# Attention with shared key/value head, null key, output norm and residual

A Trainium2 kernel in Tile, and a series of changes to it. Each change is traced through the code, then its result is given.

The kernel normalises 64 batches of 128 tokens, projects queries, keys and values, applies causal and masked attention with a null key, projects the result, normalises again and adds the residual. TensorE writes projections, scores and outputs into PSUM; VectorE and ScalarE evacuate them, and GpSimd does subtractions, powers and softmax scaling. Batches go in groups of four and then in pairs. Queries of group 0 come from plain products and seven-product sums, and the main loop shown uses the seven-product form. Buffers are tagged tiles, many with `bufs=1`, and the tracked reads and writes of each tile order the engines.

## The inputs

The reference program's inputs, by name, type and shape:

~~~text
x: float32 [64, 128, 512]
fside_16xSxS_0: float32 [16, 128, 128]
cond_64: float32 [64, 64]
mask_BxS_bk0: bool [64, 128]
L0_cond_g_in: float32 [512]
L0_cond_null_attn_bias: float32 [16]
L0_cond_Wq: float32 [512, 1024]
L0_cond_Wkv: float32 [512, 128]
L0_cond_Wo: float32 [1024, 512]
L0_cond_g_out: float32 [512]
~~~

## The kernel

This version passes the check below. Parts that the changes do not touch are left out, as marked.

~~~python
from contextlib import ExitStack
import concourse.bass as bass
import concourse.tile as tile
from concourse import mybir
from concourse.masks import make_identity
from concourse._compat import with_exitstack
FP = mybir.dt.float32
U8 = mybir.dt.uint8
AF = mybir.ActivationFunctionType
ALU = mybir.AluOpType
AX = mybir.AxisListType
PSUM = bass.MemoryType.PSUM
@with_exitstack
def kernel_body(
    ctx: ExitStack,
    tc: tile.TileContext,
    x: bass.AP,
    attn_bias: bass.AP,
    cond: bass.AP,
    mask: bass.AP,
    g_in: bass.AP,
    null_bias: bass.AP,
# ... lines 23 to 27 left out
):
    nc = tc.nc
    B, N, DIM = x.shape
    H = attn_bias.shape[0]
    DH = w_kv.shape[1] // 2
    P = 128
    KC = DIM // P
    NC = H // 2
    HC = NC // 2
    GB = 4
    NG = B // GB
    TOK = GB * N
    KVN = 2 * DH
    Q = 32
    NQ = P // Q
    NF = NC // 2
    R8 = 2 * NF
    NL = DH
    ROW = 1 + NL + N + 1
    LK, UK = slice(1, 1 + NL), slice(1 + NL, 1 + NL + N)
    assert NQ == GB and NQ == KC
    PLACE = 0, 1, 3, 2
    EPS = 1e-5
    NEG = -1.0e38
    XB = 4
    assert N == P and DH == 64 and TOK == 512
    ctx.enter_context(tc.manual_schedule())
    const = ctx.enter_context(tc.tile_pool(name="const", bufs=1))
    ps_s = ctx.enter_context(tc.tile_pool(name="ps_s", bufs=1, space=PSUM))
    ps_q = ctx.enter_context(tc.tile_pool(name="ps_q", bufs=1, space=PSUM))
    ps_y = ctx.enter_context(tc.tile_pool(name="ps_y", bufs=1, space=PSUM))
    ps_two = ctx.enter_context(tc.tile_pool(name="ps_w", bufs=1, space=PSUM))
    class Turns:
        last = 1
        def tile(self, shape, dtype, tag, name, again=False):
            if not again:
                self.last = 1 - self.last
            return ps_two.tile(shape, dtype, tag=f"{tag}{self.last}", name=name)
    ps_w = Turns()
    xp = ctx.enter_context(tc.tile_pool(name="xp", bufs=XB))
    rp = ctx.enter_context(tc.tile_pool(name="rp", bufs=2))
    xs, res, m8s = {}, {}, {}
    mms, wishes, done = [], [], {}
    def matmul(*args, free=False, **kw):
        mms.append([nc.tensor.matmul(*args, **kw).ins, free])
    def ahead(*keys):
        for key in keys:
            wishes.extend((len(mms), i) for i in done.get(key, ()))
    def waits_ahead():
# ... lines 77 to 79 left out
        for n, producer in wishes:
# ... lines 81 to 83 left out
            tc.add_manual_dep(
                mms[n - 1][0], producer.name, sync, reason="a later matmul's operand"
            )
    def load_x(m, queue=nc.sync):
        g, t = divmod(m, GB)
        pool, tag = (rp, "res") if m in (XB + 1, XB + 2) else (xp, "x")
        xs[m] = wM if m == XB else pool.tile([P, DIM], FP, tag=tag, name=f"x_{m}")
# ... lines 91 to 96 left out
    def load_res(b):
        pool, tag = (rp, "res")
        if b >= B - 5:
            pool, tag = (gp, "xT") if b == B - 1 else (xp, "x")
        res[b] = pool.tile([P, DIM], FP, tag=tag, name=f"res_{b}")
        nc.sync.dma_start(out=res[b], in_=x[b])
    gp = ctx.enter_context(tc.tile_pool(name="gp", bufs=2))
    def load_mask(g):
        m8s[g] = gp.tile([P, TOK], U8, tag="m8", name=f"m8_{g}", bufs=1)
        nc.sync.dma_start(
            out=m8s[g],
            in_=mask[g * GB : (g + 1) * GB].rearrange("b n -> (b n)").partition_broadcast(P),
        )
    wq = const.tile([P, KC, H * DH], FP, name="wq")
    gin = const.tile([P, KC], FP, name="gin")
    gin8 = const.tile([P, KC], FP, name="gin8")
    wkv = const.tile([P, KC, KVN], FP, name="wkv")
    nkv = const.tile([P, 1], FP, name="nkv")
    nbp = const.tile([P, R8], FP, name="nbp")
    nv2 = const.tile([P, 1], FP, name="nv2")
    nbh = const.tile([P, H], FP, name="nbh")
    biasp = const.tile([P, R8, ROW], FP, name="biasp")
    wo = const.tile([P, NC, DIM], FP, name="wo")
    gob = const.tile([P, DIM], FP, name="gob")
    wq_r = w_q.rearrange("(kc p) f -> p kc f", p=P)
    firsts = slice(0, H * DH // 2), slice(H * DH // 2, H * DH)
    def load_wq(queue, kc, half):
        queue.dma_start(
            out=wq[:, kc, firsts[half]], in_=wq_r[:, kc, firsts[half]]
        )
    wM = const.tile([P, DIM], FP, name="wM")
    wR = const.tile([P, 2, P], FP, name="wR")
# ... lines 129 to 147 left out
    def load_null_value():
        for r in range(2):
            nc.sync.dma_start(
                out=nv2[r * DH : (r + 1) * DH, :], in_=cond[1].unsqueeze(1)
            )
# ... lines 153 to 163 left out
    def causal(u):
        for rows, keys, base in (
            (slice(u * DH, (u + 1) * DH), LK, 0),
            (slice(u * DH, u * DH + Q), UK, N - Q),
            (slice(u * DH + Q, (u + 1) * DH), UK, N - 2 * Q),
        ):
            nc.gpsimd.affine_select(
                biasp[rows, :, keys],
                biasp[rows, :, keys],
                pattern=[[0, R8], [-1, keys.stop - keys.start]],
                compare_op=ALU.is_ge,
                fill=NEG,
                base=base,
                channel_multiplier=1,
            )
    def null_shift(u):
        rows = slice(u * DH, (u + 1) * DH)
        nc.vector.tensor_copy(
            nbp[rows].rearrange("p (r f) -> p r f", r=2),
            nbh[rows, u * R8 : (u + 1) * R8].rearrange("p (f r) -> p r f", r=2),
        )
        nc.vector.tensor_tensor(
            biasp[rows, :, 1 : ROW - 1],
            biasp[rows, :, 1 : ROW - 1],
            nbp[rows].unsqueeze(2).broadcast_to([DH, R8, NL + N]),
            ALU.subtract,
        )
    def load_late():
        load_mask(1)
        nc.sync.dma_start(out=wo, in_=w_o.rearrange("(c p) e -> p c e", p=P))
        nc.sync.dma_start(out=gob, in_=g_out.partition_broadcast(P))
    make_identity(nc, ident)
    nhalf = const.tile([P, 1], FP, name="nhalf")
    nc.gpsimd.memset(nhalf, -0.5)
    neg = const.tile([P, 1], FP, name="neg")
# ... lines 199 to 201 left out
    warm = const.tile([P, 1], FP, name="warm")
    nc.scalar.activation(warm, nhalf, AF.Exp)
    mneg = const.tile([P, GB, ROW], FP, name="mneg")
    nc.gpsimd.memset(mneg[:, :, 0 : ROW : ROW - 1], 0.0)
    sp = ctx.enter_context(tc.tile_pool(name="sp", bufs=2))
    bp = ctx.enter_context(tc.tile_pool(name="bp", bufs=2))
    hp = ctx.enter_context(tc.tile_pool(name="hp", bufs=2))
    small = ctx.enter_context(tc.tile_pool(name="small", bufs=4))
    dp = ctx.enter_context(tc.tile_pool(name="dp", bufs=2, space=bass.MemoryType.DRAM))
    xT, qT, vr = {}, {}, {}
    stats = {}
    def norm_sums(m):
        st = small.tile([P, 6], FP, tag="st", name=f"st_{m}")
        nc.vector.bn_stats(st, xs[m])
        stats[m] = st
    def norm_stats(m):
        if m not in stats:
            norm_sums(m)
        st = stats.pop(m)
        mv = small.tile([P, 2], FP, tag="mv", name=f"mv_{m}")
        nc.vector.bn_aggr(mv, st)
        rstd = small.tile([P, 1], FP, tag="rstd", name=f"rstd_{m}")
        nc.vector.tensor_scalar(rstd, mv[:, 1:2], EPS, None, ALU.add)
        nc.gpsimd.tensor_tensor(rstd, rstd, nhalf, ALU.pow)
        stats[m] = mv, rstd
    def two_stats(tiles, name):
        mv = small.tile([P, 2, 2], FP, tag=f"mv{name}", name=f"mv{name}")
        rstd = small.tile([P, 2], FP, tag=f"rs{name}", name=f"rs{name}")
        sts = []
        for t in tiles:
            st = small.tile([P, 6], FP, tag="st", name="st")
# ... lines 233 to 239 left out
    def two_nmr(mv, rstd, name):
        nmr = small.tile([P, 2], FP, tag=f"nm{name}", name=f"nm{name}")
# ... lines 242 to 252 left out
    def norm_nmr(m):
        mv, rstd = stats[m]
        nmr = small.tile([P, 1], FP, tag="nmr", name=f"nmr_{m}")
        nc.vector.tensor_scalar(nmr, mv[:, 0:1], rstd, -1.0, ALU.mult, ALU.mult)
        xnmr[m] = nmr
    def norm_apply(m):
        if m >= GB and m not in xnmr:
            norm_nmr(m)
        if m in stats:
            mv, rstd = stats.pop(m)
        if isinstance(xnmr.get(m), tuple):
            xnmr[m], rstd = xnmr[m]
        xm = xs[m]
        if m < GB:
            nc.vector.tensor_scalar(
                xm, xm, mv[:, 0:1], rstd, ALU.subtract, ALU.mult
            )
        else:
            nc.scalar.activation(
                xm, xm, AF.Identity, bias=xnmr.pop(m), scale=rstd
            )
    def norm_T(m):
        g, t = divmod(m, GB)
        if t == 0:
            xT[g] = gp.tile([P, GB, KC, N], FP, tag="xT", name=f"xT_{g}")
        xh = xs.pop(m)
        pt = ps_w.tile([P, KC, P], FP, tag="w", name=f"pxT_{m}")
        for kc in range(KC):
            nc.tensor.transpose(pt[:, kc, :], xh[:, kc * P : (kc + 1) * P], ident)
        for at, to, n in ((0, 0, 2), (3, 2, 1), (2, 3, 1)):
            nc.scalar.copy(
                xT[g][:, t, :, to * Q : (to + n) * Q], pt[:, :, at * Q : (at + n) * Q]
            )
    xbs = {}
    def tokens_T(m):
        g, t = divmod(m, GB)
        if t == 0:
            xbs[g] = hp.tile([P, NQ, KC, NQ, Q], FP, tag="xb", name=f"xb_{g}", bufs=1)
        nc.vector.transpose(
            xbs[g][:, :, :, PLACE[t], :].rearrange("p j c q -> p c j q"),
            xs.pop(m).rearrange("p (c j k) -> p c j k", c=KC, k=Q),
        )
    xds = {}
    def tokens_out(g):
        xds[g] = dp.tile([P, NQ, KC * NQ * Q], FP, tag="xd", name=f"xd_{g}")
        nc.sync.dma_start(
            out=xds[g], in_=xbs.pop(g).rearrange("p j c t q -> p j (c t q)")
        )
    def tokens_in(g):
        xT[g] = gp.tile([P, GB, KC, N], FP, tag="xT", name=f"xT_{g}")
# ... lines 303 to 310 left out
    K_ROWS, V_ROWS = slice(0, DH), slice(DH, P)
    kT = hp.tile([P, NQ, GB, Q], FP, tag="kT", name="kT", bufs=1)
    vTs = {}
    def kv_pair(m, room=None):
        g, t = divmod(m, GB)
        if room is None:
            two = ps_s.tile([P, 2, DIM], FP, tag="s", name=f"pkv_{m}")
            pkv = two[:, 0, 0 : 2 * N]
        else:
            pool, tag = room
            pkv = pool.tile([P, 2 * N], FP, tag=tag, name=f"pkv_{m}")
        for kc in range(KC):
            matmul(
                pkv,
                wkv[:, kc, :],
                xT[g][:, t : t + 2, kc, :],
                start=(kc == 0),
                stop=(kc == KC - 1),
                free=kc > 0,
            )
        return pkv
    def null_negative():
        nc.vector.tensor_scalar(nkv[K_ROWS], nkv[K_ROWS], -1.0, None, ALU.mult)
    def kv_pair_out(m, pkv):
        g, t = divmod(m, GB)
        if t == 0:
            vTs[g] = hp.tile([P, GB, N], FP, tag="kv", name=f"vT_{g}", bufs=1)
        two = slice(t, t + 2)
        nc.vector.tensor_scalar(
            vTs[g][V_ROWS, two],
            pkv[V_ROWS].rearrange("p (t n) -> p t n", t=2),
            nkv[V_ROWS],
            None,
            ALU.subtract,
        )
        src = pkv[K_ROWS].rearrange("p (t i q) -> p t i q", t=2, i=NQ)
        out = kT[K_ROWS, :, two].rearrange("p i t q -> p t i q")
        for at, to, n in ((0, 0, 2), (3, 2, 1), (2, 3, 1)):
            nc.scalar.activation(
                out[:, :, to : to + n],
                src[:, :, at : at + n],
                AF.Identity,
                bias=nkv[K_ROWS],
            )
        done["k", m // 2] = [
            nc.sync.dma_start(out=kT[V_ROWS, :, two], in_=kT[K_ROWS, :, two]).ins
        ]
    def values_T(g):
        vb = hp.tile([P, GB * NQ, Q], FP, tag="vb", name=f"vb_{g}", bufs=1)
        nc.vector.transpose(
            vb[V_ROWS], vTs[g][V_ROWS].rearrange("p t (j q) -> p (t j) q", q=Q)
        )
        vd = dp.tile([Q, GB * NQ, DH], FP, tag="vd", name=f"vd_{g}")
        for at in range(0, DH, Q):
            nc.sync.dma_start(
                out=vd[:, :, at : at + Q], in_=vb[DH + at : DH + at + Q]
            )
        vr[g] = hp.tile([P, GB, NQ, DH], FP, tag="vr", name=f"vr_{g}")
        done["v", g] = []
        for s in range(NQ):
            move = nc.sync.dma_start(
                out=vr[g][s * Q : (s + 1) * Q].rearrange("p t j d -> p (t j) d"),
                in_=vd,
            )
            done["v", g].append(move.ins)
    HK, HT, HF = KC // 2, TOK // 2, H * DH // 2
    lo_k, hi_k = slice(0, HK), slice(HK, KC)
    lo_t, hi_t = slice(0, HT), slice(HT, TOK)
    wS = const.tile([P, 3, HK, HF], FP, name="wS")
    a11, a12 = wq[:, lo_k, 0:HF], wq[:, hi_k, 0:HF]
    a21, a22 = wq[:, lo_k, HF:], wq[:, hi_k, HF:]
    s1, s2, s4 = (wS[:, i] for i in range(3))
    s3 = a21
    xS, prod = {}, {}
    q_tags = {}
    def q_tiles(g, j, tags):
        for h, tag in enumerate(tags):
            qT[g, j, h] = gp.tile(
                [P, 2, GB // 2, 2, 2, DH], FP, tag=tag, name=f"qT_{g}_{j}_{h}", bufs=1
            )
            q_tags[g, j, h] = tag
    def q_next(g, h):
        q_tiles(g, h, [q_tags[g - 1, j, h] for j in range(2)])
    def q_part(g, c, h):
        f = c % NF
        return qT[g, f // 2, h][:, f % 2, :, :, c // NF, :]
    def q_whole(g, j, u, h):
        return qT[g, j, h][:, :, :, :, u, :]
    def q_room(c, h):
        if c == 0 and h == 0:
            for j in range(2):
                q_tiles(0, j, [f"q{2 * j + i}" for i in range(2)])
        return ps_q.tile([P, 2, N], FP, tag="ac"[c % 2], name=f"pq_{c}_{h}")
    def q_mm(pq, c, h, t=slice(0, 2)):
        two = slice(2 * h + t.start, 2 * h + t.stop)
        for kc in (0, 3, 2, 1):
            nc.tensor.matmul(
                pq[:, t],
                wq[:, kc, c * P : (c + 1) * P],
                xT[0][:, two, kc, :],
                start=(kc == 0),
                stop=(kc == 1),
            )
    def q_copy(pq, c, h):
        nc.scalar.copy(
            q_part(0, c, h), pq.rearrange("p t (h i) -> p t h i", h=2)
        )
    def q_half(c, h):
        pq = q_room(c, h)
        q_mm(pq, c, h)
        q_copy(pq, c, h)
    def q_batches(cs):
        pqs = [q_room(c, 0) for c in cs]
        for t in range(2):
            for pq, c in zip(pqs, cs):
                q_mm(pq, c, 0, slice(t, t + 1))
        for pq, c in zip(pqs, cs):
            q_copy(pq, c, 0)
    def pair_sums():
        lo, hi = xT[0][:, 2], xT[0][:, 3]
        b11, b12, b21, b22 = lo[:, lo_k], hi[:, lo_k], lo[:, hi_k], hi[:, hi_k]
        two = [
            gp.tile([P, 2, HK, N], FP, tag=tag, name=f"xP_{tag}", bufs=1)
            for tag in ("xI2", "xI3")
        ]
        t1, t2, t3, t4 = (t[:, i] for t in two for i in range(2))
        for o, p, m in (
            (t1, b12, b11),
            (t2, b22, t1),
            (t3, b22, b12),
            (t4, b21, t2),
        ):
            nc.gpsimd.tensor_tensor(o, p, m, ALU.subtract)
        pair_x.update({1: b11, 2: b21, 3: b22, 4: t4, 5: t1, 6: t2, 7: t3})
    pair_x = {}
    def pair_product(k, pool, tag, start=True):
        if start:
            prod["p" + tag] = pool.tile([P, NF, N], FP, tag=tag, name=f"pp{k}")
        w = {1: a11, 2: a12, 3: s4, 4: a22, 5: s1, 6: s2, 7: s3}[k]
        for f in range(NF):
            for kc in range(HK):
                first = start and f == 0 and kc == 0
                nc.tensor.matmul(
                    prod["p" + tag][:, f],
                    w[:, kc, f * P : (f + 1) * P],
                    pair_x[k][:, kc],
                    start=first,
                    stop=(kc == HK - 1),
                    skip_group_check=not (start and f == 0),
                )
    PAIR_KEPT = {"p1": (0, 0), "u2": (0, 1), "u3": (1, 0)}
    def pair_place(j, u, t):
        return qT[0, j, 1][:, :, t, :, u, :]
    def pair_source(tag, j):
        return prod["p" + tag][:, 2 * j : 2 * j + 2].rearrange(
            "p f (i d) -> p f i d", d=DH
        )
    def pair_keep(tag, name=None):
        u, t = PAIR_KEPT[name] if name else (1, 0)
        for j in range(2):
            nc.scalar.copy(pair_place(j, u, t), pair_source(tag, j))
    def pair_out(u, t, tag, name):
        for j in range(2):
            nc.vector.tensor_tensor(
                pair_place(j, u, t),
                pair_source(tag, j),
                pair_place(j, *PAIR_KEPT[name]),
                ALU.add,
            )
    def weight_sum(k):
        o, p, m, op = {
            1: (s1, a21, a22, ALU.add),
            2: (s2, s1, a11, ALU.subtract),
            4: (s4, a12, s2, ALU.subtract),
            3: (s3, a11, a21, ALU.subtract),
        }[k]
        nc.vector.tensor_tensor(o, p, m, op)
    def token_sum(g, k):
        xS[g, k] = gp.tile([P, GB // 2, HK, N], FP, tag=f"xS{k}", name=f"xS{k}_{g}", bufs=1)
        lo, hi = xT[g][:, 0 : GB // 2], xT[g][:, GB // 2 :]
        b11, b12 = lo[:, :, lo_k], hi[:, :, lo_k]
        b21, b22 = lo[:, :, hi_k], hi[:, :, hi_k]
        p, m = {
            1: (b12, b11),
            2: (b22, xS.get((g, 1))),
            3: (b22, b12),
            4: (b21, xS.get((g, 2))),
        }[k]
        done["x", g, k] = [nc.gpsimd.tensor_tensor(xS[g, k], p, m, ALU.subtract).ins]
    def product(g, f, k, pool, tag, start=True):
        if start:
            prod[tag] = pool.tile([P, HT], FP, tag=tag, name=f"p{tag}_{g}_{f}_{k}")
        w, t = operands(g, k)
        for kc in range(HK):
            matmul(
                prod[tag],
                w[:, kc, f * P : (f + 1) * P],
                t[:, :, kc, :],
                start=(start and kc == 0),
                stop=(kc == HK - 1),
                skip_group_check=not start,
                free=kc > 0,
            )
    def operands(g, k):
        lo, hi = xT[g][:, 0 : GB // 2], xT[g][:, GB // 2 :]
        t1, t2, t3, t4 = (xS.get((g, i)) for i in range(1, 5))
        return {
            1: (a11, lo[:, :, lo_k]),
            2: (a12, lo[:, :, hi_k]),
            3: (s4, hi[:, :, hi_k]),
            4: (a22, t4),
            5: (s1, t1),
            6: (s2, t2),
            7: (s3, t3),
        }[k]
    KEPT = {"p1": (0, 0), "u2": (0, 1), "u3": (HC, 0)}
    def keep(tag, g, f, name):
        u, h = KEPT[name]
        nc.scalar.copy(
            q_part(g, u + f, h), prod[tag].rearrange("p (t h i) -> p t h i", t=2, h=2)
        )
    def q_out(g, c, h, tag, name=None):
        o = q_part(g, c, h)
        p = prod[tag].rearrange("p (t h i) -> p t h i", t=2, h=2)
        if name is None:
            nc.scalar.copy(o, p)
        else:
            u, k = KEPT[name]
            nc.vector.tensor_tensor(o, p, q_part(g, u + c % NF, k), ALU.add)
    def product_two(g, j, k, pool, tag, start=True):
        if start:
            prod[tag] = pool.tile([P, 2, HT], FP, tag=tag, name=f"p{tag}_{g}_{j}_{k}")
        w, t = operands(g, k)
        for i in range(2):
            f = 2 * j + i
            for kc in range(HK):
                first = start and i == 0 and kc == 0
                matmul(
                    prod[tag][:, i],
                    w[:, kc, f * P : (f + 1) * P],
                    t[:, :, kc, :],
                    start=first,
                    stop=(kc == HK - 1),
                    skip_group_check=not (start and i == 0),
                    free=i + kc > 0,
                )
    def keep_two(tag, g, j, name):
        u, h = KEPT[name]
        nc.scalar.copy(
            q_whole(g, j, u // HC, h).rearrange("p f t h i -> p (f t h) i"),
            prod[tag].rearrange("p f (n i) -> p (f n) i", i=DH),
        )
    def q_out_two(g, j, u, h, tag, name):
        v, k = KEPT[name]
        nc.vector.tensor_tensor(
            q_whole(g, j, u, h).rearrange("p f t h i -> p (f t h) i"),
            prod[tag].rearrange("p f (n i) -> p (f n) i", i=DH),
            q_whole(g, j, v // HC, k).rearrange("p f t h i -> p (f t h) i"),
            ALU.add,
        )
    def quarters(w):
        v = w.rearrange("p k (h f m) -> p k f h m", h=2, f=2)
        return v[:, 0, 0], v[:, 1, 0], v[:, 0, 1], v[:, 1, 1]
    wL = const.tile([P, 3, 2, P], FP, name="wL")
    wN = const.tile([P, 3, 2, P], FP, name="wN")
    v12 = wM.rearrange("p (i h m) -> p i h m", i=2, h=2)
    ROOMS = {
# ... lines 578 to 595 left out
    def token_sums_inner(g, k):
# ... lines 597 to 603 left out
        x = gp.tile([P, n, N], FP, tag=f"xI{k}", name=f"xI{k}_{g}", bufs=1)
        if n == 4:
            t1, t3, t2, t4 = (x[:, i] for i in range(4))
            sums = ((x[:, 0:2], b[:, 1], b[:, :, 0]),)
        else:
            t1, t2, t4 = (x[:, i] for i in range(3))
            t3 = b12
            sums = (t1, b12, b11), (t3, b22, b12)
        inner_x[k, g] = {1: b11, 2: b21, 3: b22, 4: t4, 5: t1, 6: t2, 7: t3}
        for o, p, m in (*sums, (t2, b22, t1), (t4, b21, t2)):
            last = nc.gpsimd.tensor_tensor(o, p, m, ALU.subtract)
        done["inner", g, k] = [last.ins]
    A2, A1, A0 = range(3)
    def inner_room(k, g, h):
        if k < 4:
            inner[k] = ps_w.tile([P, 4, N], FP, "w", f"pi{k}_{g}_{h}", again=(k == 3))
        else:
            two = ps_s.tile([P, 2, 4, N], FP, tag="s", name=f"pi4_{g}_{h}")
            inner[k] = two[:, 0]
    def inner_products(k, g, h, which):
        for i in which:
# ... lines 625 to 639 left out
    DEST = {2: (0, 0), 3: (0, 1), 4: (1, 0)}
# ... lines 641 to 658 left out
    def mask_neg(g):
        m8 = m8s.pop(g).rearrange("p (t j) -> p t j", t=GB)
        for keys, m in ((LK, m8[:, :, 0:NL]), (UK, m8)):
            nc.scalar.activation(
                mneg[:, :, keys], m, AF.Identity, bias=neg, scale=-NEG
            )
    def bias_add(b, parts=(slice(0, ROW),)):
        g, t = divmod(b, GB)
        if b < B - 1:
            S[b] = sp.tile([P, R8, ROW], FP, tag="s", name=f"s_{b}", bufs=3)
        else:
            S[b] = hp.tile([P, R8, ROW], FP, tag="xb", name=f"s_{b}", bufs=1)
# ... lines 671 to 679 left out
    KEYS = LK, UK
    WITH_NULL = slice(0, 1 + NL), slice(1 + NL, ROW)
    def rooms(b, hf, tiles):
        nk = N if hf == 1 else NL
        return [
            pool.tile([P, NF, nk], FP, tag=tag, name=f"sc_{b}_{hf}_{tag}")
            for pool, tag in tiles
        ]
    def scores(b, hf, tiles=None):
        g, t = divmod(b, GB)
        nk = N if hf == 1 else NL
        if tiles is None:
            whole = ps_s.tile([P, 2, NF * nk], FP, tag="s", name=f"ps_{b}_{hf}")
# ... lines 693 to 720 left out
    def scores_max(b, hf):
        if hf == 0:
            nmax[b] = small.tile([P, 2, R8], FP, tag="nmax", name=f"nmax_{b}")
        nc.vector.tensor_reduce(
            nmax[b][:, hf], S[b][:, :, WITH_NULL[hf]], AX.X, ALU.max, negate=True
        )
    def exps(b, hf, lo=0, hi=R8):
        if hf == 0 and lo == 0:
            rsum[b] = small.tile([P, 2, R8], FP, tag="rsum", name=f"rsum_{b}")
# ... lines 730 to 738 left out
    def exps_half(b, hf):
        exps(b, hf)
        rinv(b, hf)
        scale(b, hf)
    rinvs = {}
    def rinv(b, hf, lo=0, hi=R8):
        if lo == 0:
            rinvs[b, hf] = small.tile([P, R8], FP, tag="rinv", name=f"rinv_{b}_{hf}")
        nc.vector.reciprocal(rinvs[b, hf][:, lo:hi], rsum[b][:, hf, lo:hi])
    def scale(b, hf, lo=0, hi=R8):
        sv = S[b][:, lo:hi, KEYS[hf]]
        nc.gpsimd.tensor_tensor(
            sv,
            sv,
            rinvs[b, hf][:, lo:hi].unsqueeze(2).broadcast_to([P, hi - lo, sv.shape[2]]),
            ALU.mult,
        )
    oT, ys = {}, {}
    sbs = {}
    def blocks_T(b, lo=0, hi=R8):
        if lo == 0:
            sbs[b] = hp.tile([P, 6, R8, Q], FP, tag="sb", name=f"sb_{b}")
        nc.vector.transpose(
            sbs[b][:, :, lo:hi].rearrange("p j e q -> p e j q"),
            S[b][:, lo:hi, 1 : ROW - 1].rearrange("p e (j k) -> p e j k", k=Q),
        )
# ... lines 765 to 767 left out
    ):
        po = [
            pool.tile([P, 2, 2, NF, Q], FP, tag=tag, name=f"po_{p}_{s}")
# ... lines 771 to 775 left out
    def values_rooms_apart(p):
        shape = [P, 2, NF, Q]
        pos[p] = [
            pool.tile(shape, FP, tag=tag, name=f"po_{p}_{s}")
# ... lines 780 to 783 left out
        two = ps_s.tile([P, 2, DIM], FP, tag="s", name=f"po_{p + 1}_s")
        n = 2 * NF * Q
        inner = [
            two[:, i, 0:n].rearrange("p (s f q) -> p s f q", s=2, f=NF)
            for i in range(2)
        ]
        pos[p + 1] = [
            ps_q.tile(shape, FP, tag="a", name=f"po_{p + 1}_0"),
            inner[0],
            inner[1],
            ps_y.tile(shape, FP, tag="X", name=f"po_{p + 1}_3"),
        ]
    WIDE = (1, 3)
# ... lines 797 to 825 left out
    def result_room(p):
        o = bp.tile([P, 2, 2, NF, N], FP, tag="oT", name=f"oT_{p}", bufs=1)
        oT[p], oT[p + 1] = o[:, :, 0], o[:, :, 1]
        return o
    def add_null(to, src, by_vector):
        if by_vector:
            nc.vector.tensor_scalar(to, src, nv2, None, ALU.add)
        else:
            nc.scalar.activation(to, src, AF.Identity, bias=nv2)
    def values_out(p, po):
        o = result_room(p)
        for s in range(NQ):
            u, i = divmod(s, 2)
            to = o[:, u].rearrange("p b f (s q) -> p s (b f) q", q=Q)[
                :, i : 4 - i : 3 - 2 * i
            ]
            add_null(to, po[s].rearrange("p s b f q -> p s (b f) q"), False)
    def values_out_one(b, part=range(4)):
        for s in part:
            src = pos[b][s]
            u, i = divmod(s, 2)
            to = oT[b][:, u].rearrange("p f (s q) -> p s f q", q=Q)[
                :, i : 4 - i : 3 - 2 * i
            ]
            add_null(to, src, i)
    HE = DIM // 2
    P_LAST = B - 2
    lo_e, hi_e = slice(0, HE), slice(HE, DIM)
    lo_c, hi_c = slice(0, HC), slice(HC, NC)
    wT = const.tile([P, 3, HC, HE], FP, name="wT")
# ... lines 856 to 859 left out
    def out_weight_sum(k):
        p, m = ((e12, e11), (e22, sums_e[0]), (e22, e12), (e21, sums_e[1]))[k]
        nc.gpsimd.tensor_tensor(sums_e[k], p, m, ALU.subtract)
    def out_sum(p, k, eng=nc.gpsimd):
        h11, h12 = oT[p][:, 0], oT[p][:, 1]
        h21, h22 = oT[p + 1][:, 0], oT[p + 1][:, 1]
        if k == 0:
            yS[p] = bp.tile([P, HC, N], FP, tag="yS", name=f"yS_{p}", bufs=1)
# ... lines 868 to 874 left out
    def out_product(p, k, pool, tag, start=True):
        key = "y" + tag
        if start and pool is ps_s:
            two = ps_s.tile([P, 2, DIM], FP, tag="s", name=f"py_{p}_{k}_s")
            prod[key] = two[:, 0, 0:HE]
        elif start:
            prod[key] = pool.tile([P, HE], FP, tag=tag, name=f"py{tag}_{p}_{k}")
# ... lines 882 to 901 left out
    Y_KEPT = {"yp1": (0, 0), "yu2": (0, 1), "yp5": (1, 1)}
    def y_half(b, e):
        if b not in ys:
            if B - 6 <= b < B - 2:
                ys[b] = gp.tile(
                    [P, DIM], FP, tag=f"xS{b - B + 7}", name=f"y_{b}", bufs=1
                )
            elif b == B - 1:
                ys[b] = gp.tile([P, DIM], FP, tag="xT", name=f"y_{b}")
            else:
                ys[b] = hp.tile([P, DIM], FP, tag="y", name=f"y_{b}", bufs=3)
        return ys[b][:, lo_e if e == 0 else hi_e]
    def out_keep(p, tag, name):
        i, e = Y_KEPT[name]
        o = y_half(p + i, e)
        if name == "yu2":
            nc.vector.tensor_copy(o, prod["y" + tag])
        else:
            nc.scalar.copy(o, prod["y" + tag])
    def out_part(b, e, tag, add=True):
        o = y_half(b, e)
        if add:
            nc.vector.tensor_tensor(o, prod["y" + tag], o, ALU.add)
        else:
            nc.scalar.copy(o, prod["y" + tag])
    yn = {}
    def pair_stats(b):
        st = small.tile([P, 6], FP, tag="st", name=f"sto_{b}")
        nc.vector.bn_stats(st, ys[b])
        mv = small.tile([P, 2], FP, tag="mvo", name=f"mvo_{b}")
        nc.vector.bn_aggr(mv, st)
        rstd = small.tile([P, 1], FP, tag="rstdo", name=f"rstdo_{b}")
        nc.vector.tensor_scalar(rstd, mv[:, 1:2], EPS, None, ALU.add)
        yn[b] = mv, rstd
    def pair_pow(b):
        nc.gpsimd.tensor_tensor(yn[b][1], yn[b][1], nhalf, ALU.pow)
    nmrs = {}
    def pair_nmr(b):
        mv, rstd = yn.pop(b)
        nmr = small.tile([P, 1], FP, tag="nmro", name=f"nmro_{b}")
        nc.vector.tensor_scalar(nmr, mv[:, 0:1], rstd, -1.0, ALU.mult, ALU.mult)
        nmrs[b] = nmr, rstd
    def pair_norm(b, odd=(None, None)):
        nmr, rstd = nmrs.pop(b)
        pool, tag = odd if b % 2 else (ps_s, "s")
        yn[b] = pool.tile([P, DIM], FP, tag=tag, name=f"yn_{b}")
        nc.scalar.activation(yn[b], ys[b], AF.Identity, bias=nmr, scale=rstd)
    def pair_gain(b):
        nc.vector.tensor_tensor(yn[b], yn[b], gob, ALU.mult)
    def pair_residual(b):
        nc.vector.tensor_tensor(ys[b], yn.pop(b), res.pop(b), ALU.add)
    def store(b):
        nc.sync.dma_start(out=out[b], in_=ys.pop(b))
    SCALED = (0, 1), (2,)
    def weights_q(kc, half):
        w = wq[:, kc, firsts[half]]
        if kc not in SCALED[half]:
            nc.vector.tensor_scalar(w, w, gin8[:, kc : kc + 1], None, ALU.mult)
        else:
            nc.scalar.activation(w, w, AF.Copy, scale=gin8[:, kc : kc + 1])
    def weights_kv():
        nc.vector.tensor_tensor(
            wkv, wkv, gin.unsqueeze(2).broadcast_to([P, KC, KVN]), ALU.mult
        )
    PAIRS = B // 2
# ... lines 967 to 1071 left out
    def late_stats(b):
        st = small.tile([P, 6], FP, tag=f"lst{b}", name=f"lst_{b}", bufs=1)
        nc.vector.bn_stats(st, ys[b])
        mv = small.tile([P, 2], FP, tag=f"lmv{b}", name=f"lmv_{b}", bufs=1)
        nc.vector.bn_aggr(mv, st)
        rstd = small.tile([P, 1], FP, tag=f"lrs{b}", name=f"lrs_{b}", bufs=1)
        nc.vector.tensor_scalar(rstd, mv[:, 1:2], EPS, None, ALU.add)
        yn[b] = mv, rstd
    def late_nmr(b):
        mv, rstd = yn.pop(b)
        nmr = small.tile([P, 1], FP, tag=f"lnm{b}", name=f"lnm_{b}", bufs=1)
        nc.vector.tensor_scalar(nmr, mv[:, 0:1], rstd, -1.0, ALU.mult, ALU.mult)
        nmrs[b] = nmr, rstd
    def late_norm(b):
        nmr, rstd = nmrs.pop(b)
        nc.scalar.activation(ys[b], ys[b], AF.Identity, bias=nmr, scale=rstd)
    def late_gain(b, eng=nc.vector):
        eng.tensor_tensor(ys[b], ys[b], gob, ALU.mult)
    def late_residual(b, eng):
        eng.tensor_tensor(ys[b], ys[b], res.pop(b), ALU.add)
        store(b)
# ... lines 1093 to 1155 left out
    def body_last():
        p = B - 2
        y = p - 2
        st = [
            small.tile([P, 2, 6], FP, tag=f"stl{i}", name=f"stl{i}", bufs=1)
# ... lines 1161 to 1212 left out
    def late_first(b):
        nc.vector.scalar_tensor_tensor(
            ys[b], ys[b], yn[b][0][:, 0:1], gob, ALU.subtract, ALU.mult
        )
    def late_second(b):
        mv, rstd = yn.pop(b)
        nc.vector.scalar_tensor_tensor(
            ys[b], ys[b], rstd, res.pop(b), ALU.mult, ALU.add
        )
        store(b)
    def last_stats(b, st):
        mv = small.tile([P, 2], FP, tag="mvo", name=f"mvo_{b}")
        nc.vector.bn_aggr(mv, st)
        rstd = small.tile([P, 1], FP, tag="rstdo", name=f"rstdo_{b}")
        nc.vector.tensor_scalar(rstd, mv[:, 1:2], EPS, None, ALU.add)
        nc.gpsimd.tensor_tensor(rstd, rstd, nhalf, ALU.pow)
        return mv, rstd
# ... lines 1230 to 1411 left out
        out_sum(p, 0)
        if sums:
            token_sum(g, 4)
        out_product(p, 1, ps_y, "X")
        out_keep(p, "X", "yp1")
        out_sum(p, 1)
        out_sum(p, 2)
        exps(b, 0, 1, 4)
        if sums:
            ahead(("x", g, 2))
        product_two(g, h, 6, ps_q, "a", start=False)
        pair_norm(l + 1, (ps_y, "Y"))
        keep_two("a", g, h, "u2")
        if xw:
            norm_apply(m)
        product_two(g, h, 5, ps_q, "c")
        exps(b, 0, 4)
        pair_gain(l + 1)
        if sums:
            ahead(("inner", g, 2))
        inner_products(2, g, h, (6,))
        inner_out(2, g, h, "01")
        out_product(p, 2, ps_w, "w")
        out_part(p, 0, "w")
        out_sum(p, 3)
        if xw:
            norm_apply(m + 1)
            tokens_T(m)
        pair_residual(l + 1)
        store(l + 1)
        rinv(b, 0)
        if xw:
            tokens_T(m + 1)
            if h == 1:
                tokens_out(g + 1)
                tokens_in(g + 1)
        for r in (p, p + 1):
            load_res(r)
        if m + 2 < B and xw:
            load_x(m + 2)
            load_x(m + 3)
        exps(a, 1, 0, 4)
        if sums:
            ahead(("x", g, 3))
        product_two(g, h, 7, ps_q, "a", start=False)
        keep_two("a", g, h, "u3")
        inner_products(2, g, h, (7, 5, 2))
        inner_out(2, g, h, "11")
        inner_out(2, g, h, "00,11")
        if sums:
            token_sums_inner(g, 3)
            token_sums_inner(g, 4)
        inner_room(3, g, h)
        inner_products(3, g, h, (1,))
        q_out_two(g, h, 1, 1, "c", "u3")
        inner_out(3, g, h, "00")
        ahead(("y", p, 0))
        out_product(p, 5, ps_y, "Y")
        exps(a, 1, 4)
        rinv(a, 1)
        scale(a, 1)
        scale(b, 0)
        out_keep(p, "Y", "yp5")
        if sums:
            ahead(("inner", g, 3))
        inner_products(3, g, h, (6, 5))
        inner_out(3, g, h, "01")
        inner_products(2, g, h, (4, 3))
        inner_out(2, g, h, "01,10")
        inner_room(4, g, h)
        inner_products(4, g, h, (1,))
        inner_out(4, g, h, "00")
        exps(b, 1, 0, 3)
        if h == 1:
            values_T(g)
        out_product(p, 6, ps_y, "X", start=False)
        out_keep(p, "X", "yu2")
        inner_products(3, g, h, (7,))
        exps(b, 1, 3)
        blocks_T(a)
        rinv(b, 1)
        scale(b, 1)
        bias_add(b + 2)
        if d == PAIRS - 3:
            bias_add(B - 1)
        if sums:
            ahead(("inner", g, 4))
        inner_products(4, g, h, (6,))
        inner_out(4, g, h, "01")
        inner_out(3, g, h, "1*")
        inner_out(3, g, h, "*1")
        inner_products(3, g, h, (2, 3, 4))
        ahead(("y", p, 2))
        out_product(p, 7, ps_y, "X", start=False)
        out_part(p + 1, 1, "X")
        inner_products(4, g, h, (7, 5, 2))
        inner_out(4, g, h, "11")
        inner_out(4, g, h, "00,11")
        q_out_two(g, h, 0, 1, "c", "u2")
        ahead(("y", p, 3))
        out_product(p, 3, ps_y, "Y", start=False)
        out_part(p, 1, "Y")
        inner_products(4, g, h, (4, 3))
        inner_out(4, g, h, "01,10")
        if d == PAIRS - 3:
            pair_stats(p)
            pair_pow(p)
        blocks_T(b)
        out_product(p, 4, ps_y, "X", start=False)
        out_part(p + 1, 0, "X", False)
    def gains_T():
        pg = ps_y.tile([P, KC], FP, tag="X", name="pg")
        nc.tensor.transpose(pg, gin_rows, ident[0:KC, 0:KC])
        nc.vector.tensor_scalar(gin8, pg, DH**-0.5, None, ALU.mult)
        nc.vector.tensor_copy(gin, pg)
    def keep_busy(k):
        pb = ps_s.tile([P, P], FP, tag="s", name="busy")
        for _ in range(k):
            nc.tensor.matmul(pb, ident, ident, start=True, stop=True)
    keep_busy(7)
    norm_stats(0)
    gains_T()
    keep_busy(5)
    weights_q(0, 0)
    norm_sums(1)
    norm_apply(0)
    norm_stats(1)
    norm_T(0)
    weights_q(3, 0)
    norm_apply(1)
    keep_busy(4)
    weights_q(1, 0)
    norm_T(1)
    weights_q(2, 0)
    load_second()
    norm_stats(2)
    norm_stats(3)
    q_batches((0, 1))
    q_batches((2,))
    norm_apply(2)
    norm_apply(3)
    norm_T(2)
    weights_kv()
    norm_T(3)
    norm_stats(4)
    pkv = kv_pair(0)
    for kc in (0, 3, 1):
        weights_q(kc, 1)
    norm_nmr(4)
    weights_q(2, 1)
    norm_apply(4)
    pkv2 = kv_pair(2, (ps_w, "w"))
    norm_stats(5)
    norm_stats(6)
    null_negative()
    kv_pair_out(0, pkv)
    norm_stats(7)
    causal(1)
    q_batches((3,))
    kv_pair_out(2, pkv2)
    load_mask(0)
    values_T(0)
    for m in (5, 6, 7):
        norm_nmr(m)
    norm_apply(5)
    q_batches((4,))
    norm_apply(6)
    norm_T(4)
    null_shift(1)
    causal(0)
    q_batches((5,))
    norm_apply(7)
    norm_T(5)
    mask_neg(0)
    weight_sum(1)
    q_batches((6,))
    norm_T(6)
    null_shift(0)
    pair_sums()
    bias_add(0, (slice(0, UK.start), slice(UK.start, ROW)))
    q_half(7, 0)
    weight_sum(2)
    norm_T(7)
    load_null_value()
    load_x(8)
    load_x(9)
    load_late()
    bias_add(1)
    scores(0, 0, ((ps_y, "Y"), (ps_w, "w")))
    scores(0, 1)
    scores_add(0, 0)
    scores_max(0, 0)
    scores_add(0, 1)
    scores_max(0, 1)
    bias_add(2)
    exps(0, 0, 0, 4)
    pair_product(1, ps_q, "a")
    pair_keep("a", "p1")
    exps(0, 0, 4)
    pair_product(2, ps_w, "w")
    rinv(0, 0)
    scale(0, 0)
    token_sum(1, 1)
    token_sum(1, 2)
    weight_sum(3)
    scores(1, 0, ((ps_y, "X"), (ps_w, "w")))
    scores(1, 1)
    scores_add(1, 0)
    scores_max(1, 0)
    scores_add(1, 1)
    scores_max(1, 1)
    exps(0, 1, 0, 4)
    pair_product(6, ps_q, "a", start=False)
    pair_keep("a", "u2")
    exps(0, 1, 4)
    rinv(0, 1)
    scale(0, 1)
    pair_out(0, 0, "w", "p1")
    weight_sum(4)
    pair_product(5, ps_q, "c")
    exps(1, 0, 0, 4)
    pair_product(7, ps_q, "a", start=False)
    pair_keep("a", "u3")
    exps(1, 0, 4)
    rinv(1, 0)
    norm_stats(8)
    norm_stats(9)
    scale(1, 0)
    pkv = kv_pair(GB)
    pair_out(1, 1, "c", "u3")
    pair_product(4, ps_q, "a", start=False)
    blocks_T(0)
    norm_nmr(8)
    norm_nmr(9)
    exps(1, 1, 0, 4)
    pair_keep("a")
    pair_product(3, ps_q, "c", start=False)
    pair_out(0, 1, "c", "u2")
    exps(1, 1, 4)
    rinv(1, 1)
    token_sum(1, 3)
    token_sum(1, 4)
    scale(1, 1)
    bias_add(3)
    for k in range(4):
        out_weight_sum(k)
    body_first(pkv)
    for d in range(1, PAIRS - 2):
        turn(d)
        (body_full if d > 3 else body)(d)
    for d in range(PAIRS - 2, PAIRS):
        turn_end(d)
        body_end(d)
    turn_end(PAIRS)
    body_last()
    waits_ahead()
_INS = [
    "x",
    "fside_16xSxS_0",
    "cond_64",
    "mask_BxS_bk0",
    "L0_cond_g_in",
    "L0_cond_null_attn_bias",
    "L0_cond_Wq",
    "L0_cond_Wkv",
    "L0_cond_Wo",
    "L0_cond_g_out",
]
_OUTS = [((64, 128, 512), "float32")]
def kernel(**inputs):
    import numpy as _np
    import concourse.bacc as _bacc
    import concourse.tile as _tile
    from concourse import mybir as _mybir
    from concourse.bass_utils import run_bass_kernel_spmd as _run
    nc = _bacc.Bacc("TRN2", target_bir_lowering=False, num_devices=1)
    arrays, args = {}, []
    for name in _INS:
        a = _np.ascontiguousarray(inputs[name])
        arrays[f"in_{name}_dram"] = a
        args.append(nc.dram_tensor(f"in_{name}_dram", a.shape, _mybir.dt.from_np(a.dtype), kind="ExternalInput").ap())
    for i, (shape, dtype) in enumerate(_OUTS):
        dt = _mybir.dt.from_np(_np.dtype(dtype))
        args.append(nc.dram_tensor(f"out_{i}_dram", shape, dt, kind="ExternalOutput").ap())
    with _tile.TileContext(nc) as tc:
        kernel_body(tc, *args)
    r = _run(nc, [arrays], core_ids=[0])
    got = tuple(r.results[0][f"out_{i}_dram"] for i in range(len(_OUTS)))
    return got[0]
~~~

## The check

Each version is built for the chip and then run in the instruction-level simulator with its race detector on. The run must end, and the outputs must be finite and agree with the reference within bounds. A version can fail by a data race (a PSUM bank conflict among them), a semaphore race, a deadlock, NaN or inf, wrong values, a read of memory that it has not written, or a refusal by the build. The simulator fills memory that was never written with NaN and refuses most reads of bytes that still belong to an earlier tile. Tile gives a tile its slot at its first write; tiles of one tag take their slots in the order in which the code first writes them, while other ready work may be reordered; a deadlock over slots is found when the kernel is built.

## Change 1, to the kernel above

~~~diff
--- before.py
+++ after.py
@@ -1528,7 +1528,7 @@
         pb = ps_s.tile([P, P], FP, tag="s", name="busy")
         for _ in range(k):
             nc.tensor.matmul(pb, ident, ident, start=True, stop=True)
-    keep_busy(7)
+    keep_busy(5)
     norm_stats(0)
     gains_T()
     keep_busy(5)
@@ -1547,7 +1547,7 @@
     norm_stats(2)
     norm_stats(3)
     q_batches((0, 1))
-    q_batches((2,))
+    q_half(2, 0)
     norm_apply(2)
     norm_apply(3)
     norm_T(2)
@@ -1579,12 +1579,12 @@
     norm_T(4)
     null_shift(1)
     causal(0)
-    q_batches((5,))
+    q_half(5, 0)
     norm_apply(7)
     norm_T(5)
     mask_neg(0)
     weight_sum(1)
-    q_batches((6,))
+    q_half(6, 0)
     norm_T(6)
     null_shift(0)
     pair_sums()
~~~

The first `keep_busy` call issues five matmuls instead of seven, and query columns 2, 5 and 6 are computed by `q_half` rather than by a one-column `q_batches`. Two things are to be checked: whether one accumulation group across both batches in `q_mm` leaves the same sums in `pq`, and whether nothing later depends on the number of matmuls written to `pb`.

`q_mm` runs `for kc in (0, 3, 2, 1)` with `start=(kc == 0)` and `stop=(kc == 1)`. With the default `t=slice(0, 2)` and `h` of 0, `two` is `slice(0, 2)`, so four matmuls each stream 2 × 128 = 256 columns of `xT[0]` into all of `pq`, 1 KiB of a 2 KiB bank. Matmuls start and complete in program order (the Trainium skill, "PSUM — Partial Sum Buffer"). The first overwrites 256 columns and the other three add to them, so each column holds the same four terms in the same order as with one group per batch.

`pb` is written by `nc.tensor.matmul(pb, ident, ident, start=True, stop=True)`, and no line reads it. Every repetition overwrites the same 128 columns with the same product, so five leave what seven leave. The call bypasses the helper `matmul`, so `mms` keeps its length and the indices stored in `wishes` do not move. The tile of tag `s` in `kv_pair(0)` opens with its own `start=(kc == 0)`. Both places hold.

Verdict: it passes the check.

Result: the version passed the check.

## Change 2, to the kernel above

~~~diff
--- before.py
+++ after.py
@@ -429,11 +429,11 @@
     def pair_sums():
         lo, hi = xT[0][:, 2], xT[0][:, 3]
         b11, b12, b21, b22 = lo[:, lo_k], hi[:, lo_k], lo[:, hi_k], hi[:, hi_k]
-        two = [
-            gp.tile([P, 2, HK, N], FP, tag=tag, name=f"xP_{tag}", bufs=1)
+        t1, t2, t3, t4 = (
+            gp.tile([P, 2, HK, N], FP, tag=tag, name=f"xP_{tag}", bufs=1)[:, i]
             for tag in ("xI2", "xI3")
-        ]
-        t1, t2, t3, t4 = (t[:, i] for t in two for i in range(2))
+            for i in range(2)
+        )
         for o, p, m in (
             (t1, b12, b11),
             (t2, b22, t1),
~~~

In `pair_sums` the `gp.tile` call moves inside the loop over `i`, so each of `t1` to `t4` is a slice of its own tile. Two things are to be checked: whether `t2` can get a slot of tag `xI2` while `t1` still has readers, and whether `t3` and `t4` can both stay live under tag `xI3` until `pair_product` has read them.

The loops give `t1` and `t2` a tile each under `xI2`, and `t3` and `t4` a tile each under `xI3`; `bufs=1` makes one slot per tag. The entry `(t1, b12, b11)` writes `t1` and takes the only `xI2` slot. The entry `(t2, b22, t1)` is the first write of `t2`, so it needs a slot, and it also reads `t1`. The tile of `t1` is released after its last reader, and its readers are this subtraction and `pair_product(5, ps_q, "c")`. The subtraction waits for a slot with one held and none free; the slot waits for the release of `t1`; the release waits for the same subtraction. The circle closes on one instruction, so no reordering opens it.

Under `xI3`, `t3` holds the one slot until `pair_product(7, ps_q, "a", start=False)` has read it, so `t3` and `t4` cannot be live together either. That shortage comes second: `(t4, b21, t2)` reads `t2`, which is never written. The build ends in a deadlock at `xI2`.

Verdict: it deadlocks.

Result: the version deadlocked.

~~~text
DeadlockException: Deadlock detected!
Tile xP_xI2_459 (needed by I-463, InstTensorTensor from kernel.py::443) is waiting for a slot of tag 'xI2' of pool 'gp' (bufs=1); all of that tag's slots are held by xP_xI2_458.
Tile sc_1_0_w_577 (needed by I-580, InstMatmult from kernel.py::72) is waiting for a slot of tag 'w1' of pool 'ps_w' (bufs=1); all of that tag's slots are held by sc_0_0_w_497.
If the tiles on a line above must be live at the same time, raise bufs= for their tag or give some of them another tag.
  line 1696, in kernel: with _tile.TileContext(nc) as tc:
~~~

## Change 3, on top of change 1

~~~diff
--- before.py
+++ after.py
@@ -1547,7 +1547,7 @@
     norm_stats(2)
     norm_stats(3)
     q_batches((0, 1))
-    q_half(2, 0)
+    q_batches((2,))
     norm_apply(2)
     norm_apply(3)
     norm_T(2)
@@ -1574,7 +1574,7 @@
     for m in (5, 6, 7):
         norm_nmr(m)
     norm_apply(5)
-    q_batches((4,))
+    q_half(4, 0)
     norm_apply(6)
     norm_T(4)
     null_shift(1)
@@ -1584,7 +1584,7 @@
     norm_T(5)
     mask_neg(0)
     weight_sum(1)
-    q_half(6, 0)
+    q_batches((6,))
     norm_T(6)
     null_shift(0)
     pair_sums()
~~~

Query columns 2 and 6 return to a one-column `q_batches`, and column 4 moves to `q_half`. Two things are to be checked: whether the second batch's `start` in `q_batches` leaves the first batch's finished sums in the same bank of `pq` intact, and whether each `pq` of tag `a` is copied out by `q_copy` before the next column's tile takes that slot.

For column 2, `q_batches` makes one `pq` of 256 fp32 columns, 1 KiB of one bank. `for t in range(2)` issues four matmuls into `pq[:, 0:1]`, then four into `pq[:, 1:2]`. The second batch's `start` clears the written-bits of the whole 2 KiB bank but not its data (the Trainium skill, "PSUM — Partial Sum Buffer"). The first batch's four matmuls stand ahead of it, matmul writes land in PSUM in issue order, and no later matmul into `pq` targets those 128 columns. `q_copy` reads data, not bits, so both halves arrive intact. Column 6 goes through the same eight matmuls.

`q_room` takes tag `"ac"[c % 2]`, so columns 2, 4 and 6 share tag `a`, with one slot in `ps_q`. Each call ends in `q_copy`, which reads all 256 columns. Column 4's `kc` 0 matmul is its tile's first write and waits for column 2's release. That copy needs column 2's matmuls, all ahead on TensorE, and nothing of column 4, so no circle forms. Column 6 waits for column 4's copy in the same way.

Verdict: it passes the check.

Result: the version passed the check.

## Change 4, to the kernel above

~~~diff
--- before.py
+++ after.py
@@ -429,11 +429,11 @@
     def pair_sums():
         lo, hi = xT[0][:, 2], xT[0][:, 3]
         b11, b12, b21, b22 = lo[:, lo_k], hi[:, lo_k], lo[:, hi_k], hi[:, hi_k]
-        two = [
-            gp.tile([P, 2, HK, N], FP, tag=tag, name=f"xP_{tag}", bufs=1)
+        t1, t2, t3, t4 = (
+            gp.tile([P, 2, HK, N], FP, tag=tag, name=f"xP_{tag}", bufs=1)[:, i]
             for tag in ("xI2", "xI3")
-        ]
-        t1, t2, t3, t4 = (t[:, i] for t in two for i in range(2))
+            for i in range(2)
+        )
         for o, p, m in (
             (t1, b12, b11),
             (t2, b22, t1),
@@ -1579,7 +1579,7 @@
     norm_T(4)
     null_shift(1)
     causal(0)
-    q_batches((5,))
+    q_half(5, 0)
     norm_apply(7)
     norm_T(5)
     mask_neg(0)
~~~

Each of `t1` to `t4` in `pair_sums` becomes a slice of a separately allocated tile, and query column 5 is computed by `q_half`. Two things are to be checked: whether the tiles under `xI2` and `xI3`, each with `bufs=1`, can be live together for as long as their readers need them, and whether `q_half(5, 0)` gives `q_copy` the same `pq` as `q_batches((5,))`.

With `bufs=1`, tag `xI2` has one slot and now two tiles, `t1` and `t2`; tag `xI3` has one slot and the tiles `t3` and `t4`. GpSimd's first subtraction writes `t1`, which fills the `xI2` slot. Its second is `(t2, b22, t1)`: output `t2`, whose slot is granted at this very write, and input `t1`. For `t2` to get the slot, `t1` must be released. For `t1` to be released, this subtraction must have read it, and so must `pair_product(5, ps_q, "c")`. The slot count is one held, one wanted, and the holder is an operand of the waiter, so the subtraction waits for itself.

The `xI3` pair is short of a slot as well, but `(t4, b21, t2)` reads the unwritten `t2`, so `xI2` is met first.

`q_half(5, 0)` issues four matmuls over both batches, `start` at `kc` 0 and `stop` at `kc` 1, and fills the same 256 columns of `pq` with the same four-term sums. That place holds; the slot circle deadlocks the build.

Verdict: it deadlocks.

Result: the version deadlocked.

~~~text
DeadlockException: Deadlock detected!
Tile xP_xI2_455 (needed by I-459, InstTensorTensor from kernel.py::443) is waiting for a slot of tag 'xI2' of pool 'gp' (bufs=1); all of that tag's slots are held by xP_xI2_454.
Tile sc_1_0_w_573 (needed by I-576, InstMatmult from kernel.py::72) is waiting for a slot of tag 'w1' of pool 'ps_w' (bufs=1); all of that tag's slots are held by sc_0_0_w_493.
If the tiles on a line above must be live at the same time, raise bufs= for their tag or give some of them another tag.
  line 1696, in kernel: with _tile.TileContext(nc) as tc:
~~~

## Change 5, on top of change 1

~~~diff
--- before.py
+++ after.py
@@ -1528,7 +1528,7 @@
         pb = ps_s.tile([P, P], FP, tag="s", name="busy")
         for _ in range(k):
             nc.tensor.matmul(pb, ident, ident, start=True, stop=True)
-    keep_busy(5)
+    keep_busy(7)
     norm_stats(0)
     gains_T()
     keep_busy(5)
@@ -1547,7 +1547,7 @@
     norm_stats(2)
     norm_stats(3)
     q_batches((0, 1))
-    q_half(2, 0)
+    q_batches((2,))
     norm_apply(2)
     norm_apply(3)
     norm_T(2)
@@ -1567,7 +1567,7 @@
     kv_pair_out(0, pkv)
     norm_stats(7)
     causal(1)
-    q_batches((3,))
+    q_half(3, 0)
     kv_pair_out(2, pkv2)
     load_mask(0)
     values_T(0)
~~~

The first `keep_busy` call issues seven matmuls again, query column 2 returns to `q_batches`, and column 3 moves to `q_half`. Two things are to be checked: whether the two groups that `q_batches` opens in one bank of `pq` for column 2 keep each other's sums, and whether `q_half(3, 0)` covers both batches of `xT[0]` with the first half of `wq` already scaled.

Column 2's `pq` is one tile of 2 × 128 fp32 columns in a single bank. `q_batches` finishes the `kc` loop `(0, 3, 2, 1)` for `t` 0 before it begins `t` 1, and the list `pqs` has one entry, so no other matmul falls between. The second group's `start` resets the written-bits of the bank and leaves stored values (the Trainium skill, "PSUM — Partial Sum Buffer"). The first group has had its fourth matmul by then, so it needs no bit any more. The second group overwrites its own 128 columns once and adds three times. Neither group writes the other's columns.

`q_half(3, 0)` takes `two` as `slice(0, 2)`, so it streams `xT[0][:, 0:2, kc, :]`, the slices that `norm_T(0)` and `norm_T(1)` fill. Their three copies cover destination blocks 0 and 1, then 2, then 3: all 128 tokens. Its weights are columns 384 to 512, inside `firsts[0]`, 0 to 512. `weights_q` for `kc` 0, 3, 1 and 2 with half 0 all stand above `q_batches((0, 1))`, and the matmuls depend on them.

Verdict: it passes the check.

Result: the version passed the check.
